# Packing the small input vectors into one load and regrouping the start-up weight loads and their semaphores

A Trainium2 kernel in raw Bass, reviewed for correctness before it was run.

## The reference

~~~python
import numpy as np
import jax
import jax.numpy as jnp
def _softmax(x, axis=-1):
    return jax.nn.softmax(x, axis=axis)
def _gelu(x):
    return jax.nn.gelu(x, approximate=True)
def _silu(x):
    return jax.nn.silu(x)
def _sigmoid(x):
    return jax.nn.sigmoid(x)
def _layernorm(x, axis=-1, eps=1e-05):
    m = jnp.mean(x, axis=axis, keepdims=True)
    v = jnp.var(x, axis=axis, keepdims=True)
    return (x - m) / jnp.sqrt(v + eps)
def _scatter_add(tgt, idx, src, axis=0):
    return tgt.at[idx].add(src)
def _segment_sum(src, seg, n):
    return jax.ops.segment_sum(src, seg, n)
kernel_name = 'mk_seq_postln_d1_jaxref_r8_65a276'
def setup_inputs(seed: int=0):
    np.random.seed(seed)
    _w = jnp.asarray
    def _L0_attn_setup():
        import jax, jax.numpy as jnp
        import numpy as np
        B_SZ, SEQ, D_MODEL = (2, 64, 128)
        EXPAND, HEAD_DIM = (2, 64)
        D_INNER = EXPAND * D_MODEL
        N_HEADS = D_INNER // HEAD_DIM
        D_STATE = 64
        EPS = 1e-06
        PROJ_DIM = 2 * D_INNER + 2 * N_HEADS * D_STATE + N_HEADS
        def _rope(x, theta):
            x0, x1 = (x[..., 0::2], x[..., 1::2])
            c, s = (jnp.cos(theta), jnp.sin(theta))
            y = jnp.stack([x0 * c - x1 * s, x0 * s + x1 * c], axis=-1)
            return y.reshape(x.shape)
        key = jax.random.key(seed)
        k = jax.random.split(key, 5)
        return {'hidden': jax.random.normal(k[0], (B_SZ, SEQ, D_MODEL), jnp.float32), 'W_in': 0.02 * jax.random.normal(k[1], (D_MODEL, PROJ_DIM), jnp.float32), 'dt_bias': 0.5 * jax.random.normal(k[2], (N_HEADS,), jnp.float32), 'A_log': 0.5 * jax.random.normal(k[3], (N_HEADS,), jnp.float32), 'norm_weight': jnp.ones((D_INNER,), jnp.float32), 'W_out': 0.02 * jax.random.normal(k[4], (D_INNER, D_MODEL), jnp.float32)}
    _L0_attn_in = _L0_attn_setup()
    def _L0_ffn_setup():
        import jax, jax.numpy as jnp
        import numpy as np
        D_MODEL = 128
        D_FF = 512
        N_EXP = 8
        TOP_K = 2
        def _gelu(x):
            return jax.nn.gelu(x, approximate=False)
        key = jax.random.key(seed)
        ks = jax.random.split(key, 12)
        s = 0.02
        return {'x': jax.random.normal(ks[0], (4, 256, D_MODEL), dtype=jnp.float32), 'shared_w1': jax.random.normal(ks[1], (D_MODEL, D_FF), dtype=jnp.float32) * s, 'shared_b1': jnp.zeros((D_FF,), jnp.float32), 'shared_w2': jax.random.normal(ks[2], (D_FF, D_MODEL), dtype=jnp.float32) * s, 'shared_b2': jnp.zeros((D_MODEL,), jnp.float32), 'router_w': jax.random.normal(ks[3], (D_MODEL, N_EXP), dtype=jnp.float32) * s, 'router_b': jnp.zeros((N_EXP,), jnp.float32), 'exp_w1': jax.random.normal(ks[4], (N_EXP, D_MODEL, D_FF), dtype=jnp.float32) * s, 'exp_b1': jnp.zeros((N_EXP, D_FF), jnp.float32), 'exp_w2': jax.random.normal(ks[5], (N_EXP, D_FF, D_MODEL), dtype=jnp.float32) * s, 'exp_b2': jnp.zeros((N_EXP, D_MODEL), jnp.float32)}
    _L0_ffn_in = _L0_ffn_setup()
    _d = {'L0_attn_hidden': _L0_attn_in['hidden'], 'L0_attn_W_in': _L0_attn_in['W_in'], 'L0_attn_dt_bias': _L0_attn_in['dt_bias'], 'L0_attn_A_log': _L0_attn_in['A_log'], 'L0_attn_norm_weight': _L0_attn_in['norm_weight'], 'L0_attn_W_out': _L0_attn_in['W_out'], 'L0_ffn_shared_w1': _L0_ffn_in['shared_w1'], 'L0_ffn_shared_b1': _L0_ffn_in['shared_b1'], 'L0_ffn_shared_w2': _L0_ffn_in['shared_w2'], 'L0_ffn_shared_b2': _L0_ffn_in['shared_b2'], 'L0_ffn_router_w': _L0_ffn_in['router_w'], 'L0_ffn_router_b': _L0_ffn_in['router_b'], 'L0_ffn_exp_w1': _L0_ffn_in['exp_w1'], 'L0_ffn_exp_b1': _L0_ffn_in['exp_b1'], 'L0_ffn_exp_w2': _L0_ffn_in['exp_w2'], 'L0_ffn_exp_b2': _L0_ffn_in['exp_b2']}
    _x0 = _d['L0_attn_hidden']
    _d['L0_attn_hidden'] = jax.random.normal(jax.random.fold_in(jax.random.key(seed), 1), (8, 256, 128), dtype=_x0.dtype)
    del _x0
    return _d
def reference(L0_attn_hidden, L0_attn_W_in, L0_attn_dt_bias, L0_attn_A_log, L0_attn_norm_weight, L0_attn_W_out, L0_ffn_shared_w1, L0_ffn_shared_b1, L0_ffn_shared_w2, L0_ffn_shared_b2, L0_ffn_router_w, L0_ffn_router_b, L0_ffn_exp_w1, L0_ffn_exp_b1, L0_ffn_exp_w2, L0_ffn_exp_b2):
    def _L0_attn_ref(hidden, W_in, dt_bias, A_log, norm_weight, W_out):
        import jax, jax.numpy as jnp
        import numpy as np
        B_SZ, SEQ, D_MODEL = (2, 64, 128)
        EXPAND, HEAD_DIM = (2, 64)
        D_INNER = EXPAND * D_MODEL
        N_HEADS = D_INNER // HEAD_DIM
        D_STATE = 64
        EPS = 1e-06
        PROJ_DIM = 2 * D_INNER + 2 * N_HEADS * D_STATE + N_HEADS
        def _rope(x, theta):
            x0, x1 = (x[..., 0::2], x[..., 1::2])
            c, s = (jnp.cos(theta), jnp.sin(theta))
            y = jnp.stack([x0 * c - x1 * s, x0 * s + x1 * c], axis=-1)
            return y.reshape(x.shape)
        b, l, _ = hidden.shape
        proj = hidden @ W_in
        hn = N_HEADS * D_STATE
        z = proj[..., :D_INNER]
        xr = proj[..., D_INNER:2 * D_INNER].reshape(b, l, N_HEADS, HEAD_DIM)
        Bm = proj[..., 2 * D_INNER:2 * D_INNER + hn].reshape(b, l, N_HEADS, D_STATE)
        Cm = proj[..., 2 * D_INNER + hn:2 * D_INNER + 2 * hn].reshape(b, l, N_HEADS, D_STATE)
        dt = jax.nn.softplus(proj[..., -N_HEADS:] + dt_bias)
        A = -jnp.exp(A_log)
        alpha = jnp.exp(dt * A)
        beta = 0.5 * dt * alpha
        gamma = 0.5 * dt
        half = D_STATE // 2
        inv_freq = 1.0 / 10000.0 ** (jnp.arange(half, dtype=jnp.float32) / half)
        theta = jnp.cumsum(dt, axis=1)[..., None] * inv_freq
        Bm = _rope(Bm, theta)
        Cm = _rope(Cm, theta)
        Bp = jnp.pad(Bm[:, :-1], ((0, 0), (1, 0), (0, 0), (0, 0)))
        xp = jnp.pad(xr[:, :-1], ((0, 0), (1, 0), (0, 0), (0, 0)))
        tl = lambda t: jnp.moveaxis(t, 1, 0)
        xs = (tl(xr), tl(Bm), tl(Cm), tl(Bp), tl(xp), tl(alpha), tl(beta), tl(gamma))
        h0 = jnp.zeros((b, N_HEADS, D_STATE, HEAD_DIM), hidden.dtype)
        def step(h, inp):
            x_t, B_t, C_t, Bprev, xprev, a, bt, g = inp
            h = a[..., None, None] * h + bt[..., None, None] * jnp.einsum('bhn,bhp->bhnp', Bprev, xprev) + g[..., None, None] * jnp.einsum('bhn,bhp->bhnp', B_t, x_t)
            y = jnp.einsum('bhn,bhnp->bhp', C_t, h)
            return (h, y)
        _, ys = jax.lax.scan(step, h0, xs)
        y = jnp.moveaxis(ys, 0, 1).reshape(b, l, D_INNER)
        y = y * jax.nn.silu(z)
        rms = jnp.sqrt(jnp.mean(y * y, axis=-1, keepdims=True) + EPS)
        y = y / rms * norm_weight
        return y @ W_out
    def _L0_ffn_ref(x, shared_w1, shared_b1, shared_w2, shared_b2, router_w, router_b, exp_w1, exp_b1, exp_w2, exp_b2):
        import jax, jax.numpy as jnp
        import numpy as np
        D_MODEL = 128
        D_FF = 512
        N_EXP = 8
        TOP_K = 2
        def _gelu(x):
            return jax.nn.gelu(x, approximate=False)
        leading = x.shape[:-1]
        d = x.shape[-1]
        xf = x.reshape(-1, d)
        T = xf.shape[0]
        h_shared = _gelu(xf @ shared_w1 + shared_b1) @ shared_w2 + shared_b2
        logits = xf @ router_w + router_b
        routing = jax.nn.softmax(logits, axis=-1)
        sel_w, sel_idx = jax.lax.top_k(routing, TOP_K)
        sel_w = sel_w / (jnp.sum(sel_w, axis=-1, keepdims=True) + 1e-09)
        combine = jnp.zeros((T, N_EXP), routing.dtype)
        combine = combine.at[jnp.arange(T)[:, None], sel_idx].add(sel_w)
        residual = jnp.zeros_like(xf)
        for e in range(N_EXP):
            h = _gelu(xf @ exp_w1[e] + exp_b1[e])
            y = h @ exp_w2[e] + exp_b2[e]
            residual = residual + combine[:, e:e + 1] * y
        out = h_shared + residual
        return out.reshape(*leading, d)
    x = L0_attn_hidden
    x = _layernorm(x + _L0_attn_ref(x, L0_attn_W_in, L0_attn_dt_bias, L0_attn_A_log, L0_attn_norm_weight, L0_attn_W_out), axis=-1)
    x = _layernorm(x + _L0_ffn_ref(x, L0_ffn_shared_w1, L0_ffn_shared_b1, L0_ffn_shared_w2, L0_ffn_shared_b2, L0_ffn_router_w, L0_ffn_router_b, L0_ffn_exp_w1, L0_ffn_exp_b1, L0_ffn_exp_w2, L0_ffn_exp_b2), axis=-1)
    return x
_drawn_inputs = setup_inputs
def setup_inputs(seed=0):
    import zlib
    import numpy as np
    out = dict(_drawn_inputs(seed))
    spreads = {'L0_attn_norm_weight': (1.0, 0.2),
     'L0_ffn_shared_b1': (0.0, 0.362),
     'L0_ffn_shared_b2': (0.0, 0.1),
     'L0_ffn_router_b': (0.0, 0.1),
     'L0_ffn_exp_b1': (0.0, 0.486),
     'L0_ffn_exp_b2': (0.0, 0.1)}
    factors = {}
    for name, (base, spread) in spreads.items():
        noise = np.random.default_rng([zlib.crc32(name.encode()), seed]).standard_normal(out[name].shape)
        drawn = base * np.exp(spread * noise) if base else spread * noise
        out[name] = jnp.asarray(drawn.astype(out[name].dtype))
    for name, factor in factors.items():
        out[name] = (out[name] * factor).astype(out[name].dtype)
    return out
~~~

## The kernel before

This version passed the check below.

Parts that the change does not touch are left out, as marked.

~~~python
from contextlib import ExitStack
import numpy as np
import concourse.bass as bass
from concourse import mybir
ALU = mybir.AluOpType
ACT = mybir.ActivationFunctionType
F32 = mybir.dt.float32
F16 = mybir.dt.float16
I32 = mybir.dt.int32
U32 = mybir.dt.uint32
AX_X = mybir.AxisListType.X
P = 128
NSEQ, L = 8, 256
T = NSEQ * L
NT = T // P
H, HD = 4, 64
HALF = 32
DI = H * HD
FF, NE = 512, 8
FC = FF // P
TS = 256
NR = 2 * T // TS + NE - 1
NS0 = 6
NU = NR + T // TS
LOOP0, LOOP1 = NS0 + 2, NS0 + (NR - 3) // 2 * 2
EARLY = 3
NSEL, NPOS = 15, 7
RW = P + 4
NROW = NE * T + TS
FILL = 10
CH = 512
NCH = T // CH
Z0, X0, B0, C0, DT0 = 0, DI, 2 * DI, 3 * DI, 4 * DI
RMS_EPS, LN_EPS = 1e-6, 1e-5
MAGIC = 12582912.0
TURN = 6.283185005187988
WS = 256.0
FAR = 1e30
def build(nc, hidden, w_in, w_dt, dt_bias, a_log, norm_w, w_out, inv_freq, w1, w2, b1, b2,
          router_w, router_b, xg, yk, out):
    ctx = ExitStack()
    with ctx:
        def sb(name, shape, dt=F32):
            return ctx.enter_context(nc.sbuf_tensor(name, shape, dt))
        def sem(name):
            return ctx.enter_context(nc.semaphore(name))
        hid = sb("hid", [P, NT, RW])
        rows = sb("rows", [P, 4, 2, 2, RW])
        hidT = sb("hidT", [P, T])
        win = sb("win", [P, 4 * DI + H])
        wdt = sb("wdt", [P, P])
        wout = sb("wout", [P, 2, P])
        vecs = sb("vecs", [P, 16])
        half = sb("half", [P, 4])
        epsr = sb("epsr", [P, 2])
        epsl = sb("epsl", [P, 4])
        rw = sb("rw", [P, NE])
        rb = sb("rb", [P, NE])
        ident = sb("ident", [P, P])
        sel = sb("sel", [P, H, P])
        ones = sb("ones", [P, L])
        dt = sb("dt", [P, T])
        cum = sb("cum", [P, T])
        cosT = sb("cosT", [P, T])
        sinT = sb("sinT", [P, T])
        sc1 = sb("sc1", [P, T])
        sc2 = sb("sc2", [P, T])
        cumK = sb("cumK", [P, NT, H])
        dtK = sb("dtK", [P, NT, H])
        gK = sb("gK", [P, NT, H])
        gx = sb("gx", [P, NT, H])
        nratio = sb("nratio", [P, NT, H])
        hTb = sb("hTb", [P, L])
        th = sb("th", [P, 2, DI])
        szr = sb("szr", [P, 4, DI])
        xs = sb("xs", [P, 4, DI])
        U = sb("U", [P, 4, L])
        V = sb("V", [P, 4, L])
        R = sb("R", [P, 4, L])
        Bm = sb("Bm", [P, H, 2, L])
        D = sb("D", [P, H, 3, P])
        E = sb("E", [P, H, 3, P])
# ... lines 83 to 97 left out
        LR = sb("LR", [P, 6 * NE])
# ... lines 99 to 147 left out
        gh = U[:, :, :].rearrange("p a b -> p (a b)").bitcast(F16).rearrange("p (r f) -> p r f", r=2)
        gl = V[:, :, :].rearrange("p a b -> p (a b)").bitcast(F16).rearrange("p (r f) -> p r f", r=2)
        xt = cum[:, 0:4 * RW].rearrange("p (r s f) -> p r s f", r=2, s=2)
        yr = cum[:, 4 * RW:4 * RW + 512].rearrange("p (r s f) -> p r s f", r=2, s=2)
        tmp = cum[:, 4 * RW + 512:4 * RW + 1024].rearrange("p (r s f) -> p r s f", r=2, s=2)
        acc = hidT[:, :].rearrange("p (n f) -> p n f", f=P)
        ytk = [tab[:, q * 1024:(q + 1) * 1024].rearrange("p (n c f) -> p n c f", n=4, c=2)
               for tab in (cosT, sinT) for q in range(2)]
        filler = Pm[:, :, :, :].rearrange("p a b c -> p (a b c)")[:, 0:FILL * RW].rearrange("p (n f) -> p n f", f=RW)
        ps = ctx.enter_context(nc.psum_tensor("ps", [P, 8, 512], F32))
        Zb = ps[:, 0, :]
        BCb = ps[:, 1:3, :].rearrange("p a b -> p (a b)").rearrange("p (f t) -> p f t", t=L)
        S0b = ps[:, 3:5, :].rearrange("p a b -> p (a b)").rearrange("p (h t) -> p h t", t=L)
        S1b = ps[:, 5, :].rearrange("p (h t) -> p h t", t=P)
        Yb = ps[:, 6, :].rearrange("p (j f) -> p j f", j=2)
        Mb = ps[:, 7, :]
        Ob = [ps[:, 4 + q, :].rearrange("p (s l d) -> p s l d", s=2, l=2) for q in range(2)]
        dtb = ps[:, 4:8, :].rearrange("p a b -> p (a b)")
        s_hid = [sem(f"s_hid{q}") for q in range(4)]
        s_w = sem("s_w")
        s_vec = sem("s_vec")
        s_rw = sem("s_rw")
        s_cst = sem("s_cst")
        s_id = sem("s_id")
        s_hT = sem("s_hT")
        s_hTc = sem("s_hTc")
        s_dtp = sem("s_dtp")
        s_abs = sem("s_abs")
        s_A = sem("s_A")
        s_Aneg = sem("s_Aneg")
        s_wo = sem("s_wo")
        s_mx = sem("s_mx")
        s_dt = sem("s_dt")
        s_gs = sem("s_gs")
        s_cum = sem("s_cum")
        s_tab = sem("s_tab")
        s_absr = sem("s_absr")
        s_cos = sem("s_cos")
        s_sin = sem("s_sin")
        s_tk = sem("s_tk")
        s_tkc = sem("s_tkc")
# ... lines 189 to 268 left out
        NVEC = 8
        @block.sync
        def _(sp):
            hv = hidden.rearrange("(n p) d -> p n d", p=P)
            for q in range(4):
                sp.dma_start(hid[:, 4 * q:4 * q + 4, 0:P], hv[:, 4 * q:4 * q + 4, :]).then_inc(s_hid[q], 16)
            def load_expert(e):
# ... lines 276 to 279 left out
                slot = bass.ds(e % 2, 1)
                src1 = w1[bass.ds(e, 1)].rearrange("o p f -> p (o f)")
                src2 = w2[bass.ds(e, 1)].rearrange("o (c p) d -> p (o c) d", p=P)
                sp.dma_start(w1r[:, slot, :].rearrange("p o f -> p (o f)"), src1).then_inc(s_we, 16)
                sp.dma_start(w2r[:, slot, :].rearrange("p o (c d) -> p (o c) d", c=FC), src2).then_inc(s_we, 16)
            sp.wait_ge(s_fr, 2)
            xf = xg.rearrange("(q p n) f -> q p n f", p=P, n=FILL)
            for q in range(NROW // (P * FILL)):
                sp.dma_start(xf[q], filler).then_inc(s_fill, 16)
# ... lines 289 to 292 left out
            def load_rows(r, par):
                row = sp.value_load(tabs[0:1, 1, bass.ds(r, 1)], min_val=0, max_val=NROW - TS)
                sp.dma_start(xt[:, par, :, :], xg[bass.ds(row, TS), :].rearrange("(p s) f -> p s f", s=2)).then_inc(s_xt[par], 16)
            sp.wait_ge(s_tb, 13)
            sp.wait_ge(s_xg, 64 * NSEQ)
# ... lines 298 to 306 left out
            reload_rows(NR - 1, (NR - 1) % 2)
            ykv = yk.rearrange("(n p c) f -> p n c f", p=P, c=2)
            sp.wait_ge(s_yk[0], 32 * ((NR + 1) // 2))
            sp.wait_ge(s_yk[1], 32 * (NR // 2))
# ... lines 311 to 318 left out
        def _(pool):
            gp = nc.gpsimd
            gp.memset(filler, 0.0).then_inc(s_fr, 1)
            pool.wait_ge(s_fr, 1)
            gp.memset(filler[:, :, P:RW], float(2 * T)).then_inc(s_fr, 1)
            gp.memset(ident[:, :], 0.0).then_inc(s_cst, 1)
            gp.memset(sel[:, :, :], 0.0).then_inc(s_cst, 1)
# ... lines 326 to 328 left out
            gp.affine_select(out=sel[:, :, :], in_=sel[:, :, :], compare_op=ALU.not_equal, fill=1.0,
                             base=0, pattern=[[-HALF, H], [0, P]], channel_multiplier=1).then_inc(s_id, 1)
            gp.memset(ones[:, :], 1.0).then_inc(s_cst, 1)
            gp.memset(half[:, :], -0.5).then_inc(s_cst, 1)
# ... lines 333 to 355 left out
            def add_next(q):
                w0, w1 = q * 512, (q + 1) * 512
                pool.wait_ge(s_dt, q + 1)
                gp.tensor_copy(sc1[:, w1 - 1:w1], dt[:, w1 - 1:w1]).then_inc(s_gs, 1)
                gp.tensor_tensor(sc1[:, w0:w1 - 1], dt[:, w0:w1 - 1], dt[:, w0 + 1:w1], ALU.add).then_inc(s_gs, 1)
            add_log(0)
            for q in range(1, 4):
# ... lines 363 to 372 left out
            def distances(b):
                for j in range(2):
# ... lines 375 to 378 left out
                    else:
                        pool.wait_ge(s_rat, 5)
                    gp.tensor_tensor(DI0[:, j, :, :], ident[:, :].rearrange("p (o t) -> p o t", o=1).broadcast_to([P, H, P]),
                                     nratio[:, bass.ds(2 * b + j, 1), :].rearrange("p o h -> p h o").broadcast_to([P, H, P]),
                                     ALU.mult).then_inc(s_di, 1)
                for j in range(2):
# ... lines 385 to 415 left out
            def route_rows(b):
# ... lines 417 to 424 left out
                for c in range(2):
                    for j in range(2):
                        gp.indirect_dma_start(
                            out=xg, out_offset=bass.IndirectOffsetOnAxis(ap=posu[:, slot(b), 2 * c + j:2 * c + j + 1], axis=0),
                            in_=rows[:, slot(b), c, j, :], in_offset=None).then_inc(s_xg, 16)
            def step(k):
                if live(k, -1):
# ... lines 432 to 444 left out
            def unit(n, par):
                if routed(n):
# ... lines 447 to 451 left out
                    for s in range(2):
                        gp.indirect_dma_start(
                            out=yk, out_offset=bass.IndirectOffsetOnAxis(ap=idc[:, par, s:s + 1], axis=0),
                            in_=yr[:, par, s, :], in_offset=None,
                            bounds_check=2 * T - 1, oob_is_err=False).then_inc(s_yk[par], 16)
                else:
# ... lines 458 to 471 left out
            def weigh_second(c):
                pool.wait_ge(s_wk, 9)
                if c > 1:
                    pool.wait_ge(s_c, 5 * (c - 1))
                pool.wait_ge(s_ytk[c], 16)
                gp.tensor_tensor(wy2[:, c % 2, :, :], ytk[c][:, :, 1, :],
                                 wk[:, 7, 4 * c:4 * c + 4].rearrange("p (n o) -> p n o", o=1).broadcast_to([P, 4, P]),
                                 ALU.mult).then_inc(s_wy2, 1)
            weigh_second(0)
            for c in range(NCH):
                if c + 1 < NCH:
                    weigh_second(c + 1)
                w = slice(4 * c, 4 * c + 4)
                pool.wait_ge(s_fmv, 4 * c + 4)
                gp.tensor_tensor(frs[:, w], fmv[:, w, 1], epsl[:, :], ALU.add).then_inc(s_frs, 1)
                pool.wait_ge(s_frs, 2 * c + 1)
                gp.tensor_tensor(frs[:, w], frs[:, w], half[:, :], ALU.pow).then_inc(s_frs, 1)
        @block.scalar
        def _(act):
            ac = nc.scalar
            act.dma_start(wdt[:, :], w_dt).then_inc(s_w, 16)
            act.dma_start(win[:, :], w_in).then_inc(s_w, 16)
            act.dma_start(vecs[:, 0:1], dt_bias).then_inc(s_vec, 16)
            act.dma_start(vecs[:, 1:2], inv_freq).then_inc(s_vec, 16)
            act.dma_start(vecs[:, 2:6], a_log).then_inc(s_vec, 16)
            act.dma_start(vecs[:, 6:8], norm_w).then_inc(s_vec, 16)
            act.dma_start(wout[:, :, :], w_out.rearrange("(c p) d -> p c d", p=P)).then_inc(s_vec, 16)
            act.dma_start(rw[:, :], router_w).then_inc(s_rw, 16)
            act.dma_start(rb[:, :], router_b).then_inc(s_rw, 16)
            act.dma_start(b1a[:, :, :], b1).then_inc(s_rw, 16)
            act.dma_start(b2a[:, :, :], b2).then_inc(s_rw, 16)
            act.wait_ge(s_vec, 80)
            ac.activation(vecs[:, 8:12], vecs[:, 2:6], ACT.Exp).then_inc(s_A, 1)
            for q in range(4):
                w = slice(q * 512, (q + 1) * 512)
                act.wait_ge(s_dtp, q + 1)
                ac.activation(sc1[:, w], dtb[:, w], ACT.Abs, bias=vecs[:, 0:1]).then_inc(s_abs, 1)
                act.wait_ge(s_abs, 2 * q + 1)
                ac.activation(sc2[:, w], sc1[:, w], ACT.Exp, scale=-1.0).then_inc(s_abs, 1)
            for q in range(4):
                w = slice(q * 512, (q + 1) * 512)
                act.wait_ge(s_abs, 2 * q + 2)
                ac.activation(sc2[:, w], sc2[:, w], ACT.Ln, bias=1.0).then_inc(s_abs, 1)
            act.wait_ge(s_hTc, 4)
            ac.copy(hTb[:, :], hidT[:, 0:L]).then_inc(s_hTb, 1)
            act.wait_ge(s_Aneg, 2)
            for q in range(4):
                w = slice(q * 512, (q + 1) * 512)
                act.wait_ge(s_tab, 3 * q + 3)
                ac.activation(sinT[:, w], sc2[:, w], ACT.Sin, scale=-TURN).then_inc(s_sin, 1)
                ac.activation(cosT[:, w], sc2[:, w], ACT.Abs).then_inc(s_absr, 1)
                act.wait_ge(s_absr, q + 1)
                ac.activation(cosT[:, w], cosT[:, w], ACT.Sin, scale=-TURN, bias=vecs[:, 12:13]).then_inc(s_cos, 1)
            act.wait_ge(s_rw, 64)
            ac.mul(b2p[:, :, 0, :], b2a[:, :, :], WS).then_inc(s_b2, 1)
            def next_tile(b):
                if not isinstance(b, int) or b > 0:
                    act.wait_ge(s_zx, 2 * b)
                ac.copy(hTb[:, :], hidT[:, bass.ts(b, L)]).then_inc(s_hTb, 1)
            def gate(b, j):
                act.wait_ge(s_zx, 2 * b + j + 1)
                if not isinstance(b, int) or b > 0:
                    act.wait_ge(s_sz, 2 * b + j - 1)
                ac.activation(th[:, j, :], Zb[:, 0:DI], ACT.Tanh, scale=0.5).then_inc(s_th, 1)
            def mask(b):
                act.wait_ge(s_rope, 2 * b + 2)
                if not isinstance(b, int) or b > 0:
                    act.wait_ge(s_S, b)
                else:
                    act.wait_ge(s_cst, 7)
                for h in range(H):
                    rows = slice(HALF * h, HALF * h + HALF)
                    ac.copy(Bm[rows, h, :, :], R[rows, 0:2, :]).then_inc(s_bm, 1)
            def exponentials(b):
                act.wait_ge(s_Dm, 2 * b + 2)
                if not isinstance(b, int) or b > 0:
                    act.wait_ge(s_P, 2 * b)
                for h in range(H):
                    ac.activation(E[:, h, :, :], D[:, h, :, :], ACT.Exp, scale=vecs[:, 2 + h:3 + h]).then_inc(s_E, 1)
            def squares(b):
                act.wait_ge(s_yg, b + 1)
                if not isinstance(b, int) or b > 0:
                    act.wait_ge(s_rm, 2 * b)
                for j in range(2):
                    ac.activation(sq[:, :], yg[:, j, :], ACT.Square, scale=DI ** -0.5, accum_out=ssq[:, j:j + 1]).then_inc(s_ssq, 1)
                    act.wait_ge(s_ssq, 2 * b + j + 1)
            def copy_yT(b):
                act.wait_ge(s_yT, b + 1)
                ac.copy(yT[:, :, :, :].rearrange("p j c t -> p (j c t)"), Mb).then_inc(s_yTc, 1)
            def copy_x1T(b):
                act.wait_ge(s_x1T, b + 1)
                if not isinstance(b, int) or b > 0:
                    act.wait_ge(s_x1l, b)
                ac.copy(x1Tb[:, :], Mb[:, 0:L]).then_inc(s_x1Tb, 1)
                act.wait_ge(s_x1Tb, b + 1)
                ac.copy(x1h[:, bass.ts(b, L)], x1Tb[:, :]).then_inc(s_x1h, 1)
            def keep_rows(b):
                act.wait_ge(s_x1, 2 * b + 2)
                ac.copy(hid[:, bass.ds(2 * b, 2), 0:P], x1[:, :, :]).then_inc(s_xrow, 1)
            def lay_rows(b):
                act.wait_ge(s_xrow, b + 1)
# ... lines 573 to 576 left out
                for c in range(2):
                    ac.copy(rows[:, slot(b), c, :, :], hid[:, bass.ds(2 * b, 2), :]).then_inc(s_rows, 1)
            def split_high(e):
                act.wait_ge(s_A, 1)
                act.wait_ge(s_we, 32 * e + 32)
                dst1 = ws1[:, 0, :] if is_shared(e) else w1h[:, bass.ds(e, 1), :].rearrange("p o f -> p (o f)")
                raw1 = w1r[:, bass.ds(e % 2, 1), :].rearrange("p o f -> p (o f)")
                raw2 = w2r[:, bass.ds(e % 2, 1), :].rearrange("p o (c d) -> p (o c) d", c=FC)
                ac.mul(dst1, raw1, WS).then_inc(s_wh, 1)
                ac.mul(w2p[:, bass.ds(e, 1), :, 0, :].rearrange("p o c d -> p (o c) d"), raw2, WS).then_inc(s_wh, 1)
            def step(k):
                if live(k, -1):
# ... lines 589 to 609 left out
            def x_high(n, par):
# ... lines 611 to 615 left out
                e = act.value_load(tabs[0:1, 0, bass.ds(r, 1)], min_val=0, max_val=NE - 1)
                ac.copy(bcur[:, par, :], b1a[:, bass.ds(e, 1), :].rearrange("p o f -> p (o f)")).then_inc(s_bc1, 1)
                act.wait_ge(s_turn, r + 1)
                if not isinstance(r, int) or r > 1:
                    act.wait_ge(s_h, 2 * n - 2)
                ac.copy(xh[:, par, :], ps[:, 6 + par, 0:TS]).then_inc(s_xh, 1)
            def gelu(n, par):
                for f in range(FC):
# ... lines 624 to 627 left out
                    if f % 2 == 0:
                        act.wait_ge(s_h, 2 * n + f // 2 + 1)
                    bias = bcur[:, par, f:f + 1] if routed(n) else b1a[:, NE, f:f + 1]
                    ac.activation(g[:, par, f * TS:(f + 1) * TS], ps[:, 2 * par + f // 2, (f % 2) * TS:(f % 2 + 1) * TS],
                                  ACT.Gelu, scale=1.0 / WS, bias=bias).then_inc(s_g, 1)
            def low_half(n, par):
                act.wait_ge(s_O, n + 1)
                if not isinstance(n, int) or n > 1:
                    act.wait_ge(s_y, n - 1)
                ac.mul(tmp[:, par, :, :], Ob[par][:, :, 1, :], 1.0 / WS).then_inc(s_ob, 1)
            def unit(n, par):
                if has(n + 3) and routed(n + 3):
# ... lines 640 to 651 left out
            keep_rows(NSEQ - 1)
            lay_rows(NSEQ - 1)
            gelu(1, 1)
            act.wait_ge(s_sel, NSEL * NSEQ)
            ac.activation(ex[:, :, :], dall[:, :, :], ACT.Exp).then_inc(s_ex, 1)
            ac.activation(wk[:, 0, :], r2all[:, :], ACT.Exp).then_inc(s_ex, 1)
            for n in range(EARLY):
                unit(n, n % 2)
            units(act, unit)
            for c in range(NCH):
                act.wait_ge(s_fnm, c + 1)
                for q in range(4):
                    ac.activation(acc[:, 4 * c + q, :], acc[:, 4 * c + q, :], ACT.Identity,
                                  scale=frs[:, 4 * c + q:4 * c + q + 1], bias=fnm[:, 4 * c + q:4 * c + q + 1]).then_inc(s_fin, 1)
        @block.vector
        def _(dve):
            v = nc.vector
            for q in range(4):
                dve.wait_ge(s_hT, q + 1)
                v.tensor_copy(hidT[:, 512 * q:512 * q + 512], ps[:, q, :]).then_inc(s_hTc, 1)
            dve.wait_ge(s_vec, 80)
            dve.wait_ge(s_A, 1)
            v.tensor_scalar(vecs[:, 2:6], vecs[:, 8:12], -1.0, None, ALU.mult).then_inc(s_Aneg, 1)
            v.memset(vecs[:, 12:13], float(np.pi / 2)).then_inc(s_Aneg, 1)
            for c in range(2):
                v.tensor_scalar(wout[:, c, :], wout[:, c, :], vecs[:, 6 + c:7 + c], None, ALU.mult).then_inc(s_wo, 1)
            def keep_columns(q):
                for n, dst in enumerate((dtK, cumK, gK)):
                    m = 3 * q + n
                    dve.wait_ge(s_tk, m + 1)
                    v.tensor_copy(dst[:, 4 * q:4 * q + 4, :],
                                  ps[:, m % 4, :].rearrange("p (n h i) -> p n h i", h=H, i=HALF)[:, :, :, 0]).then_inc(s_tkc, 1)
            for q in range(4):
                w = slice(q * 512, (q + 1) * 512)
                dve.wait_ge(s_abs, 2 * q + 1)
                v.tensor_scalar(dt[:, w], dtb[:, w], vecs[:, 0:1], 0.0, ALU.add, ALU.max).then_inc(s_mx, 1)
            dve.wait_ge(s_cst, 3)
            for q in range(4):
                w = slice(q * 512, (q + 1) * 512)
                if q > 0:
                    keep_columns(q - 1)
                dve.wait_ge(s_dt, q + 1)
                for b in (2 * q, 2 * q + 1):
                    wb = slice(b * L, (b + 1) * L)
                    v.tensor_tensor_scan(cum[:, wb], ones[:, :], dt[:, wb], 0.0, ALU.mult, ALU.add).then_inc(s_cum, 1)
                dve.wait_ge(s_cum, 2 * q + 2)
                v.tensor_scalar(sinT[:, w], cum[:, w], vecs[:, 1:2], float(1 / (2 * np.pi)), ALU.mult, ALU.mult).then_inc(s_tab, 1)
                dve.wait_ge(s_tab, 3 * q + 1)
                v.tensor_scalar(cosT[:, w], sinT[:, w], MAGIC, None, ALU.add).then_inc(s_tab, 1)
                dve.wait_ge(s_tab, 3 * q + 2)
                v.scalar_tensor_tensor(out=sc2[:, w], in0=cosT[:, w], scalar=MAGIC, in1=sinT[:, w],
                                       op0=ALU.subtract, op1=ALU.subtract).then_inc(s_tab, 1)
            keep_columns(3)
            dve.wait_ge(s_tkc, 12)
            v.tensor_scalar(gK[:, :, :], gK[:, :, :], 1e-30, None, ALU.max).then_inc(s_rat, 1)
            dve.wait_ge(s_rat, 1)
            v.tensor_scalar(gx[:, :, :], gK[:, :, :], 0.25, None, ALU.mult).then_inc(s_rat, 1)
            v.reciprocal(nratio[:, :, :], gK[:, :, :]).then_inc(s_rat, 1)
            dve.wait_ge(s_rat, 3)
# ... lines 711 to 713 left out
            def bcast(ap, n):
                return ap.rearrange("p o h -> p h o").broadcast_to([P, H, n])
            def gate(b, j):
                ring = 2 * (b % 2)
# ... lines 718 to 727 left out
            def turn(b):
# ... lines 729 to 731 left out
                else:
                    dve.wait_ge(s_cos, 4)
                    dve.wait_ge(s_sin, 4)
                for tab, dst in ((cosT, U), (sinT, V)):
                    v.tensor_tensor(dst[:, :, :], BCb, tab[:, bass.ts(b, L)].rearrange("p (o t) -> p o t", o=1)
                                    .broadcast_to([P, 4, L]), ALU.mult).then_inc(s_uv, 1)
            def distances(b):
                dve.wait_ge(s_cb, b + 1)
# ... lines 740 to 751 left out
                                E[:, :, 0:2, :].rearrange("p h a t -> p h (a t)"), ALU.mult).then_inc(s_P, 1)
                v.tensor_tensor(Pm[:, :, 2, :], S1b, E[:, :, 2, :], ALU.mult).then_inc(s_P, 1)
            def gated(b):
                dve.wait_ge(s_pv, b + 1)
                dve.wait_ge(s_sz, 2 * b + 2)
                if not isinstance(b, int) or b > 0:
                    dve.wait_ge(s_yT, b)
                    dve.wait_ge(s_ssq, 2 * b)
                v.tensor_tensor(yg[:, :, :], Yb, szr[:, bass.ds(2 * (b % 2), 2), :], ALU.mult).then_inc(s_yg, 1)
            def norm(b):
                dve.wait_ge(s_o, b + 1)
                dve.wait_ge(s_rm, 2 * b + 2)
                for j in range(2):
                    v.scalar_tensor_tensor(out=x1p[:, j, :], in0=Mb[:, j * P:(j + 1) * P], scalar=rms[:, j:j + 1],
                                           in1=hid[:, bass.ds(2 * b + j, 1), 0:P].rearrange("p o d -> p (o d)"),
                                           op0=ALU.mult, op1=ALU.add).then_inc(s_x1p, 1)
                for j in range(2):
                    dve.wait_ge(s_x1p, 2 * b + j + 1)
                    v.bn_stats(st[:, j, :], x1p[:, j, :]).then_inc(s_st, 1)
                for j in range(2):
                    dve.wait_ge(s_rw, 64)
                    dve.wait_ge(s_st, 2 * b + j + 1)
                    v.bn_aggr(mv[:, j, :], st[:, j, :]).then_inc(s_mv, 1)
            def norm_out(b):
                dve.wait_ge(s_rstd, 2 * b + 2)
                if not isinstance(b, int) or b > 0:
                    dve.wait_ge(s_x1T, b)
                    dve.wait_ge(s_xrow, b)
                for j in range(2):
                    v.tensor_scalar(x1[:, j, :], x1p[:, j, :], mv[:, j, 0:1], rstd[:, j:j + 1],
                                    ALU.subtract, ALU.mult).then_inc(s_x1, 1)
            def keep_logits(b):
                dve.wait_ge(s_lg, b + 1)
                v.tensor_copy(LR[:, 0:2 * NE], Mb[:, L:L + 2 * NE]).then_inc(s_lgc, 1)
            def positions(b):
                dve.wait_ge(s_rk, b + 1)
                v.tensor_copy(LR[:, 2 * NE:6 * NE], ps[:, 6, 0:4 * NE]).then_inc(s_rkc, 1)
                dve.wait_ge(s_rkc, b + 1)
                if isinstance(b, int) and b == 0:
                    dve.wait_ge(s_cst, 14)
                else:
# ... lines 793 to 800 left out
                v.tensor_tensor(pq[:, :, :, :], o12[:, :, :, :], pos[:, :, :].rearrange("p (o j) e -> p o j e", o=1)
                                .broadcast_to([P, 2, 2, NE]), ALU.mult).then_inc(s_pos, 1)
                dve.wait_ge(s_pos, n + 5)
                v.tensor_reduce(pf[:, :], pq[:, :, :, :].rearrange("p c j e -> p (c j) e"), AX_X, ALU.add).then_inc(s_pos, 1)
# ... lines 805 to 809 left out
            def row2(i):
                return rr[:, i, :].rearrange("p (j o) -> p j o", o=1).broadcast_to([P, 2, NE])
            def choose(b):
                n = NSEL * b
                dve.wait_ge(s_lgc, b + 1)
                v.tensor_tensor(lg[:, :, :], LR[:, 0:2 * NE].rearrange("p (j e) -> p j e", j=2),
                                rb[:, :].rearrange("p (o e) -> p o e", o=1).broadcast_to([P, 2, NE]), ALU.add).then_inc(s_sel, 1)
                dve.wait_ge(s_sel, n + 1)
                v.tensor_reduce(rr[:, 0, :], lg[:, :, :], AX_X, ALU.max).then_inc(s_sel, 1)
# ... lines 819 to 946 left out
            dve.wait_ge(s_tb, 2)
            v.tensor_scalar(tb[:, 2, :], tb[:, 1, :], MAGIC, None, ALU.add).then_inc(s_tb, 1)
            dve.wait_ge(s_tb, 3)
            v.tensor_scalar(tb[:, 3, :], tb[:, 2, :], MAGIC, None, ALU.subtract).then_inc(s_tb, 1)
            dve.wait_ge(s_tb, 4)
            v.tensor_tensor_scan(tb[:, 4, :], ones[:, 0:NE], tb[:, 3, :], 0.0, ALU.mult, ALU.add).then_inc(s_tb, 1)
            dve.wait_ge(s_tb, 5)
            m = NE - 1
            v.tensor_tensor(tg[:, :, 0:m], iotaR[:, :, 0:m],
                            tb[:, 4, 0:m].rearrange("p (o e) -> p o e", o=1).broadcast_to([P, NR + 1, m]), ALU.is_ge).then_inc(s_tb, 1)
            dve.wait_ge(s_tb, 6)
            v.tensor_reduce(tr[:, 0, :], tg[:, :, 0:m], AX_X, ALU.add).then_inc(s_tb, 1)
            v.tensor_tensor(tg2[:, :, 0:m], tg[:, :, 0:m],
                            tb[:, 3, 0:m].rearrange("p (o e) -> p o e", o=1).broadcast_to([P, NR + 1, m]), ALU.mult).then_inc(s_tb, 1)
            dve.wait_ge(s_tb, 8)
            v.tensor_reduce(tr[:, 1, :], tg2[:, :, 0:m], AX_X, ALU.add).then_inc(s_tb, 1)
            dve.wait_ge(s_tb, 9)
            v.tensor_tensor(tr[:, 2, :], iotaR[:, :, 0], tr[:, 1, :], ALU.subtract).then_inc(s_tb, 1)
            dve.wait_ge(s_tb, 10)
            v.tensor_scalar(tr[:, 3, :], tr[:, 2, :], float(T // TS), float(TS), ALU.min, ALU.mult).then_inc(s_tb, 1)
            dve.wait_ge(s_tb, 11)
            v.scalar_tensor_tensor(out=tabs[:, 1, :], in0=tr[:, 0, :], scalar=float(T), in1=tr[:, 3, :],
                                   op0=ALU.mult, op1=ALU.add).then_inc(s_tb, 1)
            v.tensor_copy(tabs[:, 0, :], tr[:, 0, :]).then_inc(s_tb, 1)
# ... lines 971 to 980 left out
            dve.wait_ge(s_wk, 4)
            v.tensor_scalar(wk[:, 5, :], wk[:, 4, :], 1e-9, None, ALU.add).then_inc(s_wk, 1)
            dve.wait_ge(s_wk, 5)
            v.reciprocal(wk[:, 6, :], wk[:, 5, :]).then_inc(s_wk, 1)
# ... lines 985 to 1006 left out
                    v.bn_aggr(fmv[:, t, :], fst[:, t, :]).then_inc(s_fmv, 1)
            def shift(c):
                w = slice(4 * c, 4 * c + 4)
                dve.wait_ge(s_frs, 2 * c + 2)
                v.scalar_tensor_tensor(out=fnm[:, w], in0=fmv[:, w, 0], scalar=-1.0, in1=frs[:, w],
                                       op0=ALU.mult, op1=ALU.mult).then_inc(s_fnm, 1)
            for c in range(NCH):
                combine(c)
                if c > 0:
                    shift(c - 1)
            shift(NCH - 1)
        @block.tensor
        def _(pe):
            te = nc.tensor
            pe.wait_ge(s_id, 1)
            for q in range(4):
                pe.wait_ge(s_hid[q], 16)
                for j in range(4):
                    m = te.transpose(ps[:, q, j * P:(j + 1) * P], hid[:, 4 * q + j, 0:P], ident[:, :])
                m.then_inc(s_hT, 1)
            pe.wait_ge(s_w, 32)
            for q in range(4):
                pe.wait_ge(s_hTc, q + 1)
                te.matmul(ps[:, 4 + q, :], wdt[:, :], hidT[:, 512 * q:512 * q + 512], start=True,
                          stop=True).then_inc(s_dtp, 1)
            for q in range(4):
                for n, (src, ready, count) in enumerate(((dt, s_dt, q + 1), (cum, s_cum, 2 * q + 2), (sc1, s_gs, 2 * q + 2))):
                    bank = (3 * q + n) % 4
                    pe.wait_ge(ready, count)
                    if 3 * q + n > 3:
                        pe.wait_ge(s_tkc, 3 * q + n - 3)
                    for j in range(4):
                        t0 = (4 * q + j) * P
                        m = te.transpose(ps[:, bank, j * P:(j + 1) * P], src[:, t0:t0 + P], ident[:, :])
                    m.then_inc(s_tk, 1)
            def spread(b):
                if not isinstance(b, int) or b > 0:
                    pe.wait_ge(s_P, 2 * b)
                for h in range(H):
                    m = te.matmul(S0b[:, h, :], sel[:, h, :], cum[:, bass.ts(b, L)], start=True, stop=True)
                m.then_inc(s_cb, 1)
# ... lines 1048 to 1095 left out
            def project_out(b):
                pe.wait_ge(s_yTc, b + 1)
                if isinstance(b, int) and b == 0:
                    pe.wait_ge(s_wo, 2)
                for j in range(2):
                    for c in range(2):
                        m = te.matmul(Mb[:, j * P:(j + 1) * P], yT[:, j, c, :], wout[:, c, :], start=(c == 0), stop=(c == 1))
                m.then_inc(s_o, 1)
            def turn_x1(b):
# ... lines 1105 to 1108 left out
            def route(b):
                pe.wait_ge(s_x1Tb, b + 1)
                for j in range(2):
                    m = te.matmul(Mb[:, L + j * NE:L + (j + 1) * NE], x1Tb[:, j * P:(j + 1) * P], rw[:, :], start=True, stop=True)
                m.then_inc(s_lg, 1)
            def rank(b):
# ... lines 1115 to 1186 left out
                    both = Ob[par][:, s, :, :].rearrange("p l d -> p (l d)")
                    te.matmul(both, one16[:, :], b2e, start=True, stop=False)
                    for f in range(FC):
                        if s == 0 and f % 2 == 0:
                            pe.wait_ge(s_gl, 2 * n + f // 2 + 1)
                        c0 = f * TS + s * P
                        te.matmul(Ob[par][:, s, 0, :], gl[:, par, c0:c0 + P], w2e[:, f, 0:P], start=False, stop=False)
                        m = te.matmul(both, gh[:, par, c0:c0 + P], w2e[:, f, :], start=False, stop=(f == FC - 1))
                m.then_inc(s_O, 1)
            def look_up(n):
                return expert(n) if has(n) and routed(n) else NE
            def unit(n, par, e=None, e2=None):
                if e is None:
                    e, e2 = look_up(n), look_up(n + 2)
                if has(n + 2):
                    first(n + 2, par, e2)
                if has(n + 3) and routed(n + 3):
                    turn_rows(n + 3, 1 - par)
                second(n, par, e)
            pe.wait_ge(s_id, 2)
            pe.wait_ge(s_rw, 64)
            pe.wait_ge(s_tkc, 12)
            pe.wait_ge(s_mx, 4)
            project_bc(0)
            steps(pe, step)
            rank(NSEQ - 3)
            turn_y(NSEQ - 1)
            project_out(NSEQ - 1)
            pe.wait_ge(s_wl, 2 * NE + 2)
            pe.wait_ge(s_b2, 2)
            pe.wait_ge(s_cst, 15)
            first(0, 0)
            turn_x1(NSEQ - 1)
            rank(NSEQ - 2)
            route(NSEQ - 1)
            first(1, 1)
            rank(NSEQ - 1)
            for n in range(EARLY):
                unit(n, n % 2)
            for n in range(EARLY, LOOP0):
                unit(n, n % 2)
# ... lines 1228 to 1253 left out
def units(engine, unit):
    for n in range(EARLY, LOOP0):
        unit(n, n % 2)
    with engine.Fori(LOOP0 // 2, LOOP1 // 2) as k:
        for par in range(2):
            unit(2 * k + par, par)
    for n in range(LOOP1, NU):
        unit(n, n % 2)
def kernel(**inputs):
    import concourse.bacc as _bacc
    from concourse.bass_utils import run_bass_kernel_spmd as _run
    a = {k: np.asarray(v) for k, v in inputs.items()}
    at, ff = "L0_attn_", "L0_ffn_"
    w_in = a[at + "W_in"]
    half = np.arange(HALF, dtype=np.float32) / np.float32(HALF)
    inv = (np.float32(1.0) / np.power(np.float32(10000.0), half)).astype(np.float32)
    arrays = {
        "hidden": a[at + "hidden"].reshape(T, P),
        "w_in": w_in,
        "w_dt": np.repeat(w_in[:, DT0:DT0 + H], HALF, axis=1),
        "dt_bias": np.repeat(a[at + "dt_bias"], HALF).reshape(P, 1),
        "a_log": np.broadcast_to(a[at + "A_log"][None, :], (P, H)),
        "norm_w": a[at + "norm_weight"].reshape(2, P).T,
        "w_out": a[at + "W_out"],
        "inv_freq": np.tile(inv, H).reshape(P, 1),
        "w1": np.concatenate([a[ff + "exp_w1"], a[ff + "shared_w1"][None]], axis=0),
        "w2": np.concatenate([a[ff + "exp_w2"], a[ff + "shared_w2"][None]], axis=0),
        "b1": np.concatenate([a[ff + "exp_b1"], a[ff + "shared_b1"][None]], axis=0).reshape(NE + 1, FC, P).transpose(2, 0, 1),
        "b2": np.concatenate([a[ff + "exp_b2"], a[ff + "shared_b2"][None]], axis=0)[None],
        "router_w": a[ff + "router_w"],
        "router_b": np.broadcast_to(a[ff + "router_b"][None, :], (P, NE)),
    }
    nc = _bacc.Bacc("TRN2", target_bir_lowering=False, num_devices=1)
    feed, args = {}, []
    for name, x in arrays.items():
        x = np.ascontiguousarray(x)
        feed[f"in_{name}"] = x
        args.append(nc.dram_tensor(f"in_{name}", x.shape, mybir.dt.from_np(x.dtype), kind="ExternalInput").ap())
    xg = nc.dram_tensor("routed_rows", (NROW, RW), F32, kind="Internal").ap()
    yk = nc.dram_tensor("routed_results", (2 * T, P), F32, kind="Internal").ap()
    out = nc.dram_tensor("out_0", (T, P), F32, kind="ExternalOutput").ap()
    build(nc, *args, xg, yk, out)
    r = _run(nc, [feed], core_ids=[0])
    return r.results[0]["out_0"].reshape(NSEQ, L, P)
~~~

## The change

The change shortens the start of the kernel. Six small inputs (dt bias, inverse frequencies, A_log, norm weight, router weight and router bias) are packed on the host into one [128, 24] array and arrive in `vecs` with one DMA. `wdt` gets its own semaphore, so the first projection does not wait for the much larger `win`. `wout` moves to the late group with the biases, and its scaling by the norm weight moves behind the dt work on the Vector engine.

~~~diff
--- before.py
+++ after.py
@@ -35,10 +35,9 @@
 MAGIC = 12582912.0
 TURN = 6.283185005187988
 WS = 256.0
 FAR = 1e30
-def build(nc, hidden, w_in, w_dt, dt_bias, a_log, norm_w, w_out, inv_freq, w1, w2, b1, b2,
-          router_w, router_b, xg, yk, out):
+def build(nc, hidden, w_in, w_dt, vectors, w_out, w1, w2, b1, b2, xg, yk, out):
     ctx = ExitStack()
     with ctx:
         def sb(name, shape, dt=F32):
             return ctx.enter_context(nc.sbuf_tensor(name, shape, dt))
@@ -49,14 +48,16 @@
         hidT = sb("hidT", [P, T])
         win = sb("win", [P, 4 * DI + H])
         wdt = sb("wdt", [P, P])
         wout = sb("wout", [P, 2, P])
-        vecs = sb("vecs", [P, 16])
+        vecs = sb("vecs", [P, 32])
         half = sb("half", [P, 4])
         epsr = sb("epsr", [P, 2])
         epsl = sb("epsl", [P, 4])
-        rw = sb("rw", [P, NE])
-        rb = sb("rb", [P, NE])
+        rw = vecs[:, 8:8 + NE]
+        rb = vecs[:, 8 + NE:8 + 2 * NE]
+        expA = sb("expA", [P, H])
+        quarter = sb("quarter", [P, 1])
         ident = sb("ident", [P, P])
         sel = sb("sel", [P, H, P])
         ones = sb("ones", [P, L])
         dt = sb("dt", [P, T])
@@ -164,8 +165,9 @@
         Ob = [ps[:, 4 + q, :].rearrange("p (s l d) -> p s l d", s=2, l=2) for q in range(2)]
         dtb = ps[:, 4:8, :].rearrange("p a b -> p (a b)")
         s_hid = [sem(f"s_hid{q}") for q in range(4)]
         s_w = sem("s_w")
+        s_wdt = sem("s_wdt")
         s_vec = sem("s_vec")
         s_rw = sem("s_rw")
         s_cst = sem("s_cst")
         s_id = sem("s_id")
@@ -488,21 +490,16 @@
                 gp.tensor_tensor(frs[:, w], frs[:, w], half[:, :], ALU.pow).then_inc(s_frs, 1)
         @block.scalar
         def _(act):
             ac = nc.scalar
-            act.dma_start(wdt[:, :], w_dt).then_inc(s_w, 16)
+            act.dma_start(wdt[:, :], w_dt).then_inc(s_wdt, 16)
+            act.dma_start(vecs[:, 0:8 + 2 * NE], vectors).then_inc(s_vec, 16)
             act.dma_start(win[:, :], w_in).then_inc(s_w, 16)
-            act.dma_start(vecs[:, 0:1], dt_bias).then_inc(s_vec, 16)
-            act.dma_start(vecs[:, 1:2], inv_freq).then_inc(s_vec, 16)
-            act.dma_start(vecs[:, 2:6], a_log).then_inc(s_vec, 16)
-            act.dma_start(vecs[:, 6:8], norm_w).then_inc(s_vec, 16)
-            act.dma_start(wout[:, :, :], w_out.rearrange("(c p) d -> p c d", p=P)).then_inc(s_vec, 16)
-            act.dma_start(rw[:, :], router_w).then_inc(s_rw, 16)
-            act.dma_start(rb[:, :], router_b).then_inc(s_rw, 16)
+            act.dma_start(wout[:, :, :], w_out.rearrange("(c p) d -> p c d", p=P)).then_inc(s_rw, 16)
             act.dma_start(b1a[:, :, :], b1).then_inc(s_rw, 16)
             act.dma_start(b2a[:, :, :], b2).then_inc(s_rw, 16)
-            act.wait_ge(s_vec, 80)
-            ac.activation(vecs[:, 8:12], vecs[:, 2:6], ACT.Exp).then_inc(s_A, 1)
+            act.wait_ge(s_vec, 16)
+            ac.activation(expA[:, :], vecs[:, 2:6], ACT.Exp).then_inc(s_A, 1)
             for q in range(4):
                 w = slice(q * 512, (q + 1) * 512)
                 act.wait_ge(s_dtp, q + 1)
                 ac.activation(sc1[:, w], dtb[:, w], ACT.Abs, bias=vecs[:, 0:1]).then_inc(s_abs, 1)
@@ -520,10 +517,10 @@
                 act.wait_ge(s_tab, 3 * q + 3)
                 ac.activation(sinT[:, w], sc2[:, w], ACT.Sin, scale=-TURN).then_inc(s_sin, 1)
                 ac.activation(cosT[:, w], sc2[:, w], ACT.Abs).then_inc(s_absr, 1)
                 act.wait_ge(s_absr, q + 1)
-                ac.activation(cosT[:, w], cosT[:, w], ACT.Sin, scale=-TURN, bias=vecs[:, 12:13]).then_inc(s_cos, 1)
-            act.wait_ge(s_rw, 64)
+                ac.activation(cosT[:, w], cosT[:, w], ACT.Sin, scale=-TURN, bias=quarter[:, 0:1]).then_inc(s_cos, 1)
+            act.wait_ge(s_rw, 48)
             ac.mul(b2p[:, :, 0, :], b2a[:, :, :], WS).then_inc(s_b2, 1)
             def next_tile(b):
                 if not isinstance(b, int) or b > 0:
                     act.wait_ge(s_zx, 2 * b)
@@ -668,14 +665,12 @@
             v = nc.vector
             for q in range(4):
                 dve.wait_ge(s_hT, q + 1)
                 v.tensor_copy(hidT[:, 512 * q:512 * q + 512], ps[:, q, :]).then_inc(s_hTc, 1)
-            dve.wait_ge(s_vec, 80)
+            dve.wait_ge(s_vec, 16)
             dve.wait_ge(s_A, 1)
-            v.tensor_scalar(vecs[:, 2:6], vecs[:, 8:12], -1.0, None, ALU.mult).then_inc(s_Aneg, 1)
-            v.memset(vecs[:, 12:13], float(np.pi / 2)).then_inc(s_Aneg, 1)
-            for c in range(2):
-                v.tensor_scalar(wout[:, c, :], wout[:, c, :], vecs[:, 6 + c:7 + c], None, ALU.mult).then_inc(s_wo, 1)
+            v.tensor_scalar(vecs[:, 2:6], expA[:, :], -1.0, None, ALU.mult).then_inc(s_Aneg, 1)
+            v.memset(quarter[:, :], float(np.pi / 2)).then_inc(s_Aneg, 1)
             def keep_columns(q):
                 for n, dst in enumerate((dtK, cumK, gK)):
                     m = 3 * q + n
                     dve.wait_ge(s_tk, m + 1)
@@ -684,8 +679,11 @@
             for q in range(4):
                 w = slice(q * 512, (q + 1) * 512)
                 dve.wait_ge(s_abs, 2 * q + 1)
                 v.tensor_scalar(dt[:, w], dtb[:, w], vecs[:, 0:1], 0.0, ALU.add, ALU.max).then_inc(s_mx, 1)
+            dve.wait_ge(s_rw, 48)
+            for c in range(2):
+                v.tensor_scalar(wout[:, c, :], wout[:, c, :], vecs[:, 6 + c:7 + c], None, ALU.mult).then_inc(s_wo, 1)
             dve.wait_ge(s_cst, 3)
             for q in range(4):
                 w = slice(q * 512, (q + 1) * 512)
                 if q > 0:
@@ -768,9 +766,9 @@
                 for j in range(2):
                     dve.wait_ge(s_x1p, 2 * b + j + 1)
                     v.bn_stats(st[:, j, :], x1p[:, j, :]).then_inc(s_st, 1)
                 for j in range(2):
-                    dve.wait_ge(s_rw, 64)
+                    dve.wait_ge(s_rw, 48)
                     dve.wait_ge(s_st, 2 * b + j + 1)
                     v.bn_aggr(mv[:, j, :], st[:, j, :]).then_inc(s_mv, 1)
             def norm_out(b):
                 dve.wait_ge(s_rstd, 2 * b + 2)
@@ -1023,9 +1021,9 @@
                 pe.wait_ge(s_hid[q], 16)
                 for j in range(4):
                     m = te.transpose(ps[:, q, j * P:(j + 1) * P], hid[:, 4 * q + j, 0:P], ident[:, :])
                 m.then_inc(s_hT, 1)
-            pe.wait_ge(s_w, 32)
+            pe.wait_ge(s_wdt, 16)
             for q in range(4):
                 pe.wait_ge(s_hTc, q + 1)
                 te.matmul(ps[:, 4 + q, :], wdt[:, :], hidT[:, 512 * q:512 * q + 512], start=True,
                           stop=True).then_inc(s_dtp, 1)
@@ -1203,9 +1201,10 @@
                 if has(n + 3) and routed(n + 3):
                     turn_rows(n + 3, 1 - par)
                 second(n, par, e)
             pe.wait_ge(s_id, 2)
-            pe.wait_ge(s_rw, 64)
+            pe.wait_ge(s_w, 16)
+            pe.wait_ge(s_vec, 16)
             pe.wait_ge(s_tkc, 12)
             pe.wait_ge(s_mx, 4)
             project_bc(0)
             steps(pe, step)
@@ -1270,19 +1269,20 @@
     arrays = {
         "hidden": a[at + "hidden"].reshape(T, P),
         "w_in": w_in,
         "w_dt": np.repeat(w_in[:, DT0:DT0 + H], HALF, axis=1),
-        "dt_bias": np.repeat(a[at + "dt_bias"], HALF).reshape(P, 1),
-        "a_log": np.broadcast_to(a[at + "A_log"][None, :], (P, H)),
-        "norm_w": a[at + "norm_weight"].reshape(2, P).T,
+        "vectors": np.concatenate([
+            np.repeat(a[at + "dt_bias"], HALF).reshape(P, 1),
+            np.tile(inv, H).reshape(P, 1),
+            np.broadcast_to(a[at + "A_log"][None, :], (P, H)),
+            a[at + "norm_weight"].reshape(2, P).T,
+            a[ff + "router_w"],
+            np.broadcast_to(a[ff + "router_b"][None, :], (P, NE))], axis=1),
         "w_out": a[at + "W_out"],
-        "inv_freq": np.tile(inv, H).reshape(P, 1),
         "w1": np.concatenate([a[ff + "exp_w1"], a[ff + "shared_w1"][None]], axis=0),
         "w2": np.concatenate([a[ff + "exp_w2"], a[ff + "shared_w2"][None]], axis=0),
         "b1": np.concatenate([a[ff + "exp_b1"], a[ff + "shared_b1"][None]], axis=0).reshape(NE + 1, FC, P).transpose(2, 0, 1),
         "b2": np.concatenate([a[ff + "exp_b2"], a[ff + "shared_b2"][None]], axis=0)[None],
-        "router_w": a[ff + "router_w"],
-        "router_b": np.broadcast_to(a[ff + "router_b"][None, :], (P, NE)),
     }
     nc = _bacc.Bacc("TRN2", target_bir_lowering=False, num_devices=1)
     feed, args = {}, []
     for name, x in arrays.items():
~~~

## The check

The check is the build for the chip, then a run in the instruction-level simulator with its race detector on. The run must end, and the outputs must be finite and agree with the reference within bounds. The ways it can end:

A. it passes
B. a data race: two accesses to the same memory (SBUF, PSUM or DRAM) that nothing orders, a PSUM bank conflict among them
C. a semaphore race: a wait that different increments can meet, or an increment or clear that is not ordered with a wait and can change what the wait sees
D. deadlock or hang: instructions wait on each other for ever, whether the build finds the cycle, the simulator stops, or the run times out
E. NaN or inf turns up in an output or on the way
F. wrong values: finite, but they differ from the reference by more than the check allows
G. a read of memory that was never written or still holds another tile's data, or an access out of bounds
H. the build refuses the kernel: no space, an operand or instruction that the hardware rules do not allow, or a check of the builder such as low-precision accumulation
I. the chip stops the program with an error

## The review, before the run

**Semaphore counts.** The Activation queue now issues six DMAs, none behind a wait.
- `s_wdt` gets 16 from `wdt`, `s_vec` gets 16 from `vectors`, and `s_w` gets 16 from `win`.
- `s_rw` gets 48 from `wout`, `b1a` and `b2a`.
- The visible waits are `s_wdt` 16, `s_w` 16, `s_vec` 16 (ScalarE, VectorE, PE) and `s_rw` 48 (ScalarE, and VectorE twice).
- Each wait equals its semaphore's full total, so a partial DMA count cannot satisfy it early. No visible wait keeps an old threshold of 80, 64 or 32.

**`vecs`, columns 0 to 23.** The only DMA writer signals `s_vec`.
- ScalarE waits for 16 before the `Exp` that reads 2:6 and before using column 0 as a bias.
- VectorE waits before reading columns 0, 1 and 6:8.
- PE reads `rw` (8:16) in `route`, after `pe.wait_ge(s_vec, 16)` ahead of `steps`.
- VectorE reads `rb` (16:24) in `choose`, long after its own wait.
- VectorE overwrites 2:6 after `s_A` 1, so the `Exp` has finished reading. ScalarE takes the negated values as scales only after `s_Aneg` 2.
- The unordered read of column 0 beside the write of 2:6 touches different bytes. The old version had the same pair.

**Columns that were scratch.** The old `Exp` result in 8:12 and the pi/2 in 12:13 would now overwrite router weights. Both moved, to `expA` and `quarter`, and every visible use follows. `quarter` is written before `s_Aneg` reaches 2, and ScalarE waits for that before the cosine. Columns 24 to 31 are never written, and no visible line reads them.

**`wout`.** The DMA now signals `s_rw`. VectorE waits for 48, scales both halves in place and raises `s_wo` to 2. PE waits for `s_wo` 2 in `project_out(0)`. The chain DMA, VectorE, PE is complete, and column 6 + c was loaded under `s_vec`.

**`win`.** PE no longer waits for it before the dt projection, which reads only `wdt` and `hidT`. The transposes that follow read `dt`, `cum` and `sc1`. The first visible use is `project_bc(0)`, behind `pe.wait_ge(s_w, 16)`.

**PE's dropped `s_rw` wait.** It covered `rw`, now under `s_vec`. The bias matmul needs `s_b2` 2 first. ScalarE reads `b1a` and `b2a` behind its own `s_rw` 48.

**Deadlock.** The new VectorE wait on `s_rw` sits before the scans. It depends only on DMAs issued at the head of the ScalarE program, so no cycle can form. `s_mx` reaches 4 before that wait.

**Host layout.** The concatenation is 1 + 1 + 4 + 2 + 8 + 8 = 24 columns, all float32, in the order the slices use. `router_w` is [128, 8], as `rw` needs. The dictionary order hidden, w_in, w_dt, vectors, w_out, w1, w2, b1, b2 matches the positional arguments of `build`.

**Operand forms.** `rw` and `rb` are now views indexed again with `[:, :]`, as `xt` and `acc` already are. Their row step is 32 elements, with unit step inside the row, at 4-byte aligned offsets.

**Space.** `vecs` grows by 64 bytes per partition, `rw` and `rb` give back 64, and `expA` and `quarter` add 20 before padding. There is one more semaphore. The kernel reuses buffers heavily, so SBUF may be tight, but the step is tiny.

**Numerics.** No arithmetic changes; only the place and time of the `wout` scaling do.

**Least trust.** The lines left out deserve the least trust. An old threshold there (`s_rw` 64, `s_vec` 80, `s_w` 32) would hang, and an old reader of `vecs[:, 12:13]` would see a router weight. All visible users were converted consistently, and the diff reaches every engine that needs these loads.

Chances: A 0.90, B 0.02, C 0.01, D 0.03, E 0.005, F 0.01, G 0.005, H 0.015, I 0.005.

Forecast: A

## The result

The version passed the check.

## Which parts matter

Each of these was run through the same check:

- the change without its part at lines 672 to 688 (from `dve.wait_ge(s_vec, 80)`) of the kernel before: deadlocked ("DeadlockException: Deadlock detected! / simulate(): machine quiescent with 37 timeline(s) still parked — deadlock: /   core 0 I-1517: parked on SemWait { wait: SyncWait { sync_type: semaphore, id: 106, ant_name: Some("s_vec"), wait_mode: sem_ge_imm, wait_value: Some(80), wait_reg: None }, receive_overhead_ns: 11 }")
- the change without its part at lines 772 to 1027 (from `dve.wait_ge(s_rw, 64)`) of the kernel before: deadlocked ("DeadlockException: Deadlock detected! / simulate(): machine quiescent with 23 timeline(s) still parked — deadlock: /   core 0 I-1521: parked on SemWait { wait: SyncWait { sync_type: semaphore, id: 113, ant_name: Some("s_abs"), wait_mode: sem_ge_imm, wait_value: Some(1), wait_reg: None }, receive_overhead_ns: 7 }")

## Why

The version holds because each regrouped load has a wait equal to the full sum of its semaphore, and because the scratch values left the columns that now carry inputs.

**Counts.** One DMA feeds each of `s_wdt`, `s_vec` and `s_w`, so each ends at 16. Three DMAs (`wout`, `b1a`, `b2a`) feed `s_rw`, so it ends at 48. The waits shown ask for 16, 16, 16 and 48. Asking for the full sum matters for `s_rw`: the DMA page of the Trainium skill says that an intermediate count does not tell which bytes have landed.

**First run with a part left out (lines 672 to 688).** `dve.wait_ge(s_vec, 80)` came back while only one DMA raised `s_vec`. In code order, the load stands at the head of the ScalarE program and gives 16. The VectorE wait follows the `hidT` copies and asks for 80, and no later increment exists. The message names that wait. The same part also restored the use of `vecs[:, 8:12]`, the pi/2 in `vecs[:, 12:13]` and the early `wout` scaling. The run stopped before any of these could show.

**Second run (lines 772 to 1027).** It restored `dve.wait_ge(s_rw, 64)` and `pe.wait_ge(s_w, 32)`. In code order:
- PE's wait for 32 stands before the matmul that raises `s_dtp`; `s_w` ends at 16.
- ScalarE's `act.wait_ge(s_dtp, q + 1)` stands before the `Abs` that raises `s_abs`.
- VectorE's `dve.wait_ge(s_abs, 2 * q + 1)` asks for 1 at q = 0.

So VectorE waits for ScalarE, ScalarE waits for PE, and PE waits for 16 increments that never come. The printed line names `s_abs` with value 1, the last link of that chain. ScalarE has its own wait for `s_abs` 1 but cannot reach it, so among the waits shown the parked one is VectorE's. The ids fit: I-1521 is four after I-1517, the `s_vec` wait named in the first run, and the wait on `s_A`, the negation and the memset stand between the two. The old `s_rw` wait in `norm` was never reached. By count it would also park, since 48 is below 64; alone, that is not run.

**Columns of `vecs`.** `rw` is now `vecs[:, 8:8 + NE]`. The old `Exp` output in 8:12 would have replaced the router weights of experts 0 to 3, and the old pi/2 in column 12 those of expert 4. The new `expA` and `quarter` prevent this. `act.wait_ge(s_Aneg, 2)` still orders the write of `quarter` before its use as the cosine bias. Keeping the old columns with correct counts is not run; wrong routing would be expected.

**`wout`.** Its load moved from `s_vec` to `s_rw`, and its scaling moved behind `dve.wait_ge(s_rw, 48)`. PE then waits for `s_wo` 2 in `project_out`. Scaling it after `s_vec` alone could touch bytes still in flight; not run.

**`win`.** The dt projection reads `wdt` and `hidT` only. `pe.wait_ge(s_w, 16)` precedes `project_bc(0)`, the first call of the main sequence. Dropping that wait is not run.

**Router inputs.** PE's `pe.wait_ge(s_vec, 16)` orders the packed load before `route`. It is also implied by `s_mx`, which VectorE raises only after its own `s_vec` wait.

The evidence does not settle whether the start became faster. It also does not test each new wait singly.

## On a chip

A simulator pass does not show how much start-up time the packed load and the later `wout` save; nothing shown measures it. The order of loads on a chip rests on full-count waits, which the DMA page of the Trainium skill gives as the point where all data has landed, and the code shown asks for full counts.

## The review in hindsight

The forecast was right. The deciding step was the table of sums and the sentence "Each wait equals its semaphore's full total, so a partial DMA count cannot satisfy it early." It covered too-small and too-large thresholds at once.

The review also said that "An old threshold there (`s_rw` 64, `s_vec` 80, `s_w` 32) would hang". The two runs bear this out for `s_vec` 80 directly and for `s_w` 32 through the chain to `s_abs`. `s_rw` 64 stood in the second run alone and was not reached there.

The second decisive step was seeing that "The old `Exp` result in 8:12 and the pi/2 in 12:13 would now overwrite router weights" and checking that both had moved. No run tested that step, but the column numbers in the code settle it. The review had no real flaw.

## What to carry to other kernels

When several loads are merged into one or moved between semaphores, add up the new increments of each semaphore and compare every wait on every engine with that sum. One threshold left at an old sum larger than the new one deadlocks the kernel when it is reached, and the message may name a wait on another engine further down; one left at a smaller sum can let the wait pass early. For waits on several DMAs in flight together that share a semaphore, ask for the full sum, since an intermediate count does not say which data has landed.
